# A change to a kernel

A Trainium2 kernel in raw Bass. Each change is traced through the code before it is run; then its result is given, and at the end why.

## The inputs

From the reference program:

~~~python
kernel_name = 'mk_recurrent_d4_jaxref_r8_50ad0c'
~~~

The reference program's inputs, by name, type and shape:

~~~text
L0_attn_x: float32 [8, 512, 128]
L0_attn_A: float32 [128]
L0_attn_B_w: float32 [128, 128]
L0_attn_Wo: float32 [128, 128]
L0_attn_bo: float32 [128]
L0_ffn_router_w: float32 [8, 128]
L0_ffn_w1: float32 [8, 128, 512]
L0_ffn_w2: float32 [8, 512, 128]
L1_attn_A: float32 [32]
L1_attn_B: float32 [32, 128]
L1_attn_C: float32 [128, 32]
L1_attn_D: float32 [128]
L1_ffn_Wp1: float32 [128, 128]
L1_ffn_bp1: float32 [128]
L1_ffn_Wp2: float32 [128, 8]
L1_ffn_bp2: float32 [8]
L1_ffn_W1: float32 [8, 128, 256]
L1_ffn_b1: float32 [8, 256]
L1_ffn_W2: float32 [8, 256, 128]
L1_ffn_b2: float32 [8, 128]
L1_ffn_Wo: float32 [128, 128]
L1_ffn_bo: float32 [128]
L2_attn_Wq: float32 [128, 128]
L2_attn_Wk: float32 [128, 32]
L2_attn_Wv: float32 [128, 32]
L2_attn_Wo: float32 [128, 128]
L2_ffn_gate_w: float32 [8, 128]
L2_ffn_gate_b: float32 [8]
L2_ffn_expert_w: float32 [8, 128, 128]
L2_ffn_expert_b: float32 [8, 128]
L3_attn_m1_in_w: float32 [128, 256]
L3_attn_m1_in_b: float32 [256]
L3_attn_m1_conv_w: float32 [128, 1, 4]
L3_attn_m1_conv_b: float32 [128]
L3_attn_m1_ssm_w: float32 [128, 32]
L3_attn_m1_ssm_b: float32 [32]
L3_attn_m1_A: float32 [32, 32]
L3_attn_m1_B: float32 [32]
L3_attn_m1_C: float32 [32]
L3_attn_m1_D: float32 [128]
L3_attn_m1_out_w: float32 [128, 128]
L3_attn_m1_out_b: float32 [128]
L3_attn_m2_in_w: float32 [128, 256]
L3_attn_m2_in_b: float32 [256]
L3_attn_m2_conv_w: float32 [128, 1, 4]
L3_attn_m2_conv_b: float32 [128]
L3_attn_m2_ssm_w: float32 [128, 32]
L3_attn_m2_ssm_b: float32 [32]
L3_attn_m2_A: float32 [32, 32]
L3_attn_m2_B: float32 [32]
L3_attn_m2_C: float32 [32]
L3_attn_m2_D: float32 [128]
L3_attn_m2_out_w: float32 [128, 128]
L3_attn_m2_out_b: float32 [128]
L3_attn_c1_w: float32 [64, 128, 3]
L3_attn_c1_b: float32 [64]
L3_attn_c4_w: float32 [64, 128, 1]
L3_attn_c5_w: float32 [128, 128, 3]
L3_attn_mem_p: float32 [32, 128]
L3_attn_mem_s: float32 [32, 128]
L3_attn_rp_w: float32 [128, 128]
L3_attn_rp_b: float32 [128]
L3_ffn_router_w: float32 [128, 8]
L3_ffn_wv: float32 [8, 128, 512]
L3_ffn_sv: float32 [8, 1, 512]
L3_ffn_w: float32 [8, 128, 512]
L3_ffn_s: float32 [8, 1, 512]
L3_ffn_w1: float32 [8, 512, 128]
L3_ffn_s1: float32 [8, 1, 128]
~~~

## The kernel

This version passes the check below. Parts that the changes do not touch are left out, as marked.

~~~python
from contextlib import ExitStack
import numpy as np
import concourse.bass as bass
from concourse import mybir
ALU = mybir.AluOpType
ACT = mybir.ActivationFunctionType
AX_X = mybir.AxisListType.X
F32 = mybir.dt.float32
F32R = mybir.dt.float32r
U32 = mybir.dt.uint32
P = 128
NB, T, D = 8, 512, 128
NQ = T // P
NE = 8
HC = 4
HEADS, HD, NG = 16, 8, 4
LN_EPS = 1e-5
SM_SCALE = float(1.0 / np.sqrt(np.float32(D)))
BN_SCALE = float(1.0 / np.float32(np.sqrt(1.0 + 1e-5)))
CH = T // 4
NLV = 9
# ... lines 22 to 28 stand in the diff
        self.place = {n: i for i, n in enumerate(names)}
        self.n = 0
    def one(self, name, lane=0):
        assert self.n % (len(self.place) * self.lanes) == self.place[name] * self.lanes + lane, name
        self.n += 1
        return self.sem, 1
    def at(self, name, rnd, lane=0):
        return self.sem, (rnd * len(self.place) + self.place[name]) * self.lanes + lane + 1
class Count:
    def __init__(self, sem):
        self.sem, self.n = sem, 0
    def one(self, by=1):
        self.n += by
        return self.sem, by
# ... lines 43 to 49 left out
def build(nc, a, out):
    V, A, PE, G, S = nc.vector, nc.scalar, nc.tensor, nc.gpsimd, nc.sync
    ctx = ExitStack()
    def sem(name):
        return ctx.enter_context(nc.semaphore(name))
    def sb(name, shape, dt=F32, c=ctx):
        return c.enter_context(nc.sbuf_tensor(name, shape, dt))
    bank = [ctx.enter_context(nc.psum_tensor(f"bank{i}", [P, T], F32)) for i in range(8)]
    def tt(o, x, y, op):
        return V.tensor_tensor(o, x, y, op)
    def ts(o, x, s1, s2, op0, op1=None):
        return V.tensor_scalar(o, x, s1, s2, op0, op1) if op1 is not None else V.tensor_scalar(o, x, s1, s2, op0)
    def stt(o, x, s, y, op0, op1):
        return V.scalar_tensor_tensor(out=o, in0=x, scalar=s, in1=y, op0=op0, op1=op1)
    def mm(o, l, r, start=True, stop=True):
        return PE.matmul(o, l, r, start=start, stop=stop)
    def fence(*events):
        for eng in (PE, V, A, G, S):
            for ev in events:
                eng.wait_ge(ev.sem, ev.n)
    X = sb("X", [P, NB * NQ, D])
    XNT = sb("XNT", [P, NB, T])
    ST = sb("ST", [P, NB, T])
    cv = sb("cv", [P, NCV])
# ... lines 74 to 87 stand in the diff
        M[n] = sb(n, list(s))
    def col(c, n=P):
        return cv[0:n, c:c + 1]
    def working(c, tag, names, ways):
        sets = []
        for k in range(ways):
            w = {n: sb(f"{n}_{k}_{tag}", [P, T], c=c) for n in names}
            for n, s in {"st": [P, NQ, 6], "mv": [P, NQ, 2], "rstd": [P, 2, NQ], "xn": [P, NQ, D],
                         "lg": [P, NQ, NE], "mx": [P, NQ, 8], "ixf": [P, NQ, 2], "sel": [P, NQ, NE],
                         "sel2": [P, NQ, NE], "ee": [P, NQ, NE], "zz": [P, 4, NQ], "w8": [P, NQ, NE]}.items():
                w[n] = sb(f"{n}_{k}_{tag}", s, c=c)
            w["ix"] = sb(f"ix_{k}_{tag}", [P, NQ, 8], U32, c=c)
# ... lines 100 to 105 stand in the diff
        return X[:, b * NQ:(b + 1) * NQ, :]
    def bn_stats(w, b):
        for q in range(NQ):
            last = V.bn_stats(w["st"][:, q, :], X[:, b * NQ + q, :])
        return last
    def bn_aggr(w):
        for q in range(NQ):
            last = V.bn_aggr(w["mv"][:, q, :], w["st"][:, q, :])
        return last
    def normed(w, b):
        for q in range(NQ):
            last = ts(w["xn"][:, q, :], X[:, b * NQ + q, :],
                      w["mv"][:, q, 0:1], w["rstd"][:, 1, q:q + 1], ALU.subtract, ALU.mult)
        return last
    def variance(w):
        return G.tensor_scalar(w["rstd"][:, 0, :], w["mv"][:, :, 1], LN_EPS, None, ALU.add)
    def rootinv(w):
        return G.tensor_tensor(w["rstd"][:, 1, :], w["rstd"][:, 0, :], expo[:], ALU.pow)
    def turned(dst, src):
        for q in range(NQ):
            last = PE.transpose(dst[:, q * P:(q + 1) * P], src(q), ident[:])
        return last
    def route(name, w, src, dst, bias=None, kind=""):
        lg, mx, ix, ixf, sel, sel2, ee, zz = (w[n] for n in ("lg", "mx", "ix", "ixf", "sel", "sel2", "ee", "zz"))
# ... lines 130 to 166 left out
    in_sem, w0_sem, w1_sem = Count(sem("loaded_in")), Count(sem("loaded_w0")), Count(sem("loaded_w1"))
    S.dma_start(X[:], a["x"].rearrange("b (q p) d -> p (b q) d", p=P)).then_inc(*in_sem.one(16))
    S.dma_start(cv[:], a["cv"]).then_inc(*in_sem.one(16))
    S.dma_start(ident[:], a["ident"]).then_inc(*in_sem.one(16))
    S.dma_start(iota[:], a["iota"].rearrange("p (q e) -> p q e", q=NQ)).then_inc(*in_sem.one(16))
    for n in ("l0_bw", "l0_rw", "l0_wo"):
        S.dma_start(M[n][:], a[n]).then_inc(*in_sem.one(16))
# ... lines 174 to 184 left out
    STEPS = T // NB
    bxs = sb("bxs", [P, 2, STEPS, NB], c=ph0)
    hs = sb("hs", [P, 2, STEPS, NB], c=ph0)
    h0 = sb("h0", [P, NB], c=ph0)
    ub = sb("ub", [P, NB], c=ph0)
# ... lines 190 to 205 stand in the diff
    pool0 = Events(sem("prep_pool"), ("var", "rstd"), 4)
    decay_sem, expo_sem = sem("decay_ready"), sem("expo_ready")
    chain_u, chain_h = sem("chain_u"), sem("chain_h")
    for eng in (PE, V, A, G):
        eng.wait_ge(*in_sem.now())
    def prep_pe():
        for r in range(2):
            for k in range(4):
                PE.wait_ge(*dve0.at("xn", r, k))
                if r:
                    PE.wait_ge(*act0.at("bxc", r - 1, k))
                turned(sets0[k]["B"][0], lambda q: sets0[k]["xn"][:, q, :]).then_inc(*pe0.one("xnT", k))
            for k in range(4):
                PE.wait_ge(*act0.at("xf", r, k))
                mm(sets0[k]["B"][0][:], M["l0_bw"][:], XNT[:, 4 * r + k, :]).then_inc(*pe0.one("bx", k))
            for k in range(4):
# ... lines 222 to 226 left out
                last.then_inc(*pe0.one("logits", k))
    def prep_act():
        A.wait_ge(decay_sem, 1)
        A.activation(decay[:, 1:2], decay[:, 0:1], ACT.Exp, scale=-1.0).then_inc(decay_sem, 1)
# ... lines 231 to 413 left out
                tt(x_tiles(4 * r + k), x_tiles(4 * r + k), tokens(w["sg"][:]), ALU.add).then_inc(*dve1.one("x", k))
# ... lines 415 to 419 left out
    for eng in (PE, V, A, G):
# ... lines 421 to 504 left out
    def l1_dve():
# ... lines 506 to 510 left out
        for r in range(2):
            lanes = [(k, sets1[k], 4 * r + k) for k in range(4)]
# ... lines 513 to 522 left out
                V.tensor_tensor_scan(w["t1"][0:32, :], ab[:], w["B"][1][0:32, :], 0.0, ALU.mult, ALU.add
                                     ).then_inc(*dve2.one("h", k))
# ... lines 525 to 567 left out
            for k, w, b in lanes:
                V.wait_ge(*pe2.at("f3", r, k))
                ts(w["t1"][:], w["B"][1][:], col(C_L1BO), 0.3, ALU.add, ALU.mult).then_inc(*dve2.one("f4", k))
            for k, w, b in lanes:
                V.wait_ge(*dve2.at("f4", r, k))
                tt(w["t1"][:], w["t1"][:], w["xf"][:], ALU.add).then_inc(*dve2.one("f5", k))
            for k, w, b in lanes:
                V.wait_ge(*act2.at("sg", r, k))
                tt(w["sT"][:], w["sT"][:], w["t1"][:], ALU.mult).then_inc(*dve2.one("p", k))
            for k, w, b in lanes:
                V.wait_ge(*pe2.at("pT", r, k))
                tt(x_tiles(b), x_tiles(b), tokens(w["B"][0][:]), ALU.add).then_inc(*dve2.one("x", k))
    def l1_pool():
        for r in range(2):
            for k in range(4):
                G.wait_ge(*dve2.at("aggr", r, k))
                variance(sets1[k]).then_inc(*pool2.one("var", k))
            for k in range(4):
                G.wait_ge(*pool2.at("var", r, k))
                rootinv(sets1[k]).then_inc(*pool2.one("rstd", k))
    l1_pe()
    l1_act()
    l1_dve()
    l1_pool()
    ph1.close()
    l1s.close()
# ... lines 594 to 898 stand in the diff
        S.dma_start(wt[:], a[n]).then_inc(*w3_sem.one(16))
    ph3 = ExitStack()
# ... lines 901 to 907 stand in the diff
    def mix2_pe():
# ... lines 909 to 914 stand in the diff
            for k, w, b in lanes:
                PE.wait_ge(*dve4.at("w", r, k))
                if r:
                    PE.wait_ge(*dve4.at("x", r - 1, k))
                for q in range(NQ):
                    last = PE.transpose(w["B"][0][0:NE, q * P:(q + 1) * P], w["w8"][:, q, :], ident[:])
                last.then_inc(*pe4.one("w8T", k))
            for k, w, b in lanes:
# ... lines 923 to 925 left out
                last.then_inc(*pe4.one("eb", k))
            for i in range(2 * NQ):
                q, h = divmod(i, 2)
                for k, w, b in lanes:
                    if i == 1:
                        PE.wait_ge(*act4.at("gt", r, k))
                    if i >= 2:
# ... lines 933 to 941 stand in the diff
            for k, w, b in lanes:
                A.wait_ge(*dve4.at("shift", r, k))
                A.activation(w["ee"][:], w["ee"][:], ACT.Exp).then_inc(*act4.one("exp", k))
            for k, w, b in lanes:
                A.wait_ge(*pe4.at("w8T", r, k))
                A.copy(w["w8T"][:], w["B"][0][0:NE, :]).then_inc(*act4.one("w8", k))
            for k, w, b in lanes:
                A.wait_ge(*pe4.at("eb", r, k))
                A.copy(w["gt"][:], w["B"][1][:]).then_inc(*act4.one("gt", k))
            for k, w, b in lanes:
                A.wait_ge(*dve4.at("a73", r, k))
                A.activation(w["sg"][:], w["gt"][:], ACT.Silu).then_inc(*act4.one("sg", k))
    def mix2_dve():
        steps = ROUTER["masked"]
        for r in range(2):
            lanes = [(k, sets3[k], 4 * r + k) for k in range(4)]
            for i, name in enumerate(steps):
                for k, w, b in lanes:
                    if name == "lg":
                        V.wait_ge(*pe4.at("logits", r, k))
                    else:
                        V.wait_ge(*dve4.at(steps[i - 1], r, k))
                    if name == "ps":
                        V.wait_ge(*act4.at("exp", r, k))
                    route(name, w, w["B"][1], w["w8"][:], M["l2_gb"][:].rearrange("p (q e) -> p q e", q=NQ)
                          ).then_inc(*dve4.one(name, k))
            for i in range(2 * NQ):
                q, h = divmod(i, 2)
                for e in range(4):
                    for k, w, b in lanes:
                        if e:
                            V.wait_ge(*dve4.at(f"a{i}{e - 1}", r, k))
                        else:
                            V.wait_ge(*pe4.at(f"e{i}", r, k))
                            if i == 0:
                                V.wait_ge(*act4.at("gt", r, k))
                            if h:
                                V.wait_ge(*dve4.at(f"a{i - 1}3", r, k))
                        gq = tokens(w["gt"][:])[:, q, :]
# ... lines 981 to 989 stand in the diff
    mix2_pe()
    mix2_act()
    mix2_dve()
    ph3.close()
# ... lines 994 to 1008 left out
    one = sb("one", [1, P], c=ph4)
# ... lines 1010 to 1042 left out
    for m in range(2):
        PE.wait_ge(*pw_dve.now())
        for s in range(4):
            for t in range(s, 4):
                src = ident[0:32, 0:32] if t == s else car[m][:, 32 * (t - s - 1):32 * (t - s)]
# ... lines 1048 to 1054 left out
    for eng in (PE, A, V):
        eng.wait_ge(*pw_dve.now())
    both = ("xs", "gate", "ssm", "e") + tuple(f"sh{k}" for k in range(7)) + ("h", "c", "o")
    pe5 = Events(sem("mixer_matmul"), ("xnT",) + tuple(f"{n}_{m}" for m in range(2) for n in both) + ("c14", "c5"))
    act5 = Events(sem("mixer_act"), ("xf", "pad_0", "gs_0", "u_0", "pad_1", "gs_1", "u_1"))
    both = ("cv0", "cv1", "cv2", "cv3", "hx", "he") + tuple(f"he{k}" for k in range(7)) + ("hf", "cu", "y", "x")
# ... lines 1061 to 1063 left out
    def mixer_pe(b):
# ... lines 1065 to 1068 left out
        for m in range(2):
            src = XNT[:, b, :] if m == 0 else w4["xres"][:]
# ... lines 1071 to 1132 left out
    def mixer_dve(b):
        t1, u, gs, xres = w4["t1"], w4["u"], w4["gs"], w4["xres"]
# ... lines 1135 to 1142 left out
        for m in range(2):
# ... lines 1144 to 1182 left out
            src, dst = (XNT[:, b, :], xres[:]) if m == 0 else (xres[:], cpad[:, 1:T + 1])
# ... lines 1184 to 1219 left out
        for _ in side:
# ... lines 1221 to 1227 left out
        for _ in side:
# ... lines 1229 to 1270 left out
        for _ in side:
# ... lines 1272 to 1292 left out
        for _ in side:
# ... lines 1294 to 1337 left out
        for _ in side:
# ... lines 1339 to 1343 left out
        tt(x_tiles(b), x_tiles(b), tokens(w5["sg"][:]), ALU.add).then_inc(x5, 1)
# ... lines 1345 to 1349 left out
        for _ in mixer_act(0):
# ... lines 1351 to 1360 left out
    def layer3_sp():
        scale_sp()
        for b in range(NB):
            S.wait_ge(x5, b + 1)
            S.dma_start(out[b].rearrange("(q p) d -> p q d", p=P), x_tiles(b)).then_inc(out_sem, 16)
        S.wait_ge(out_sem, 16 * NB)
# ... lines 1367 to 1373 left out
_OUT_SHAPE = (NB, T, D)
def _rope():
    inv = (1.0 / np.float32(10000.0) ** (np.arange(0, D, 2, dtype=np.float32) / np.float32(D))).astype(np.float32)
    ang = (np.arange(T, dtype=np.float32)[:, None] * inv[None, :]).astype(np.float32)
# ... lines 1378 to 1385 stand in the diff
    swk = np.arange(32).reshape(-1, 2)[:, ::-1].reshape(-1)
    z = np.zeros(P, np.float32)
    a = {"x": i["L0_attn_x"], "l0_wo": t(i["L0_attn_Wo"].T), "l0_bw": t(i["L0_attn_B_w"].T),
         "l0_rw": t(i["L0_ffn_router_w"].T)}
    cols = [i["L0_attn_A"], i["L0_attn_bo"], np.tile(i["L1_attn_A"], 4), i["L1_attn_D"], i["L1_ffn_bp1"],
            i["L1_ffn_bo"], np.concatenate([i["L3_attn_c1_b"], z[0:64]]), z]
    for m in ("m1", "m2"):
        g = lambda n: i[f"L3_attn_{m}_{n}"]
        cols += [g("in_b")[0:D], g("in_b")[D:], g("conv_b")] + [g("conv_w")[:, 0, k] for k in range(4)]
# ... lines 1395 to 1407 stand in the diff
    a["l1_wp1"], a["l1_wp2"], a["l1_wo"] = i["L1_ffn_Wp1"], i["L1_ffn_Wp2"], i["L1_ffn_Wo"]
    a["l1_bp2"] = np.tile(i["L1_ffn_bp2"], (P, 1))
    b1 = i["L1_ffn_b1"].reshape(NE, 2, P).transpose(2, 1, 0)
# ... lines 1411 to 1431 stand in the diff
    a["l3_rw"] = i["L3_ffn_router_w"]
    a["l3_wv"], a["l3_w"] = i["L3_ffn_wv"].transpose(1, 0, 2), i["L3_ffn_w"].transpose(1, 0, 2)
    a["l3_w1"] = i["L3_ffn_w1"].reshape(NE, HC, P, D).transpose(2, 0, 1, 3).reshape(P, NE, T)
    a["l3_sv"], a["l3_s"] = i["L3_ffn_sv"][:, 0, :], i["L3_ffn_s"][:, 0, :]
# ... lines 1436 to 1447 left out
~~~

## The check

Each version is built for the chip and then run in the instruction-level simulator with its race detector on. The run must end, and the outputs must be finite and agree with the reference within bounds. A version can fail by a data race, a semaphore race, a deadlock, NaN or inf, wrong values, a read of memory that it has not written, or a refusal by the build. The simulator fills memory that was never written with NaN and refuses most reads of bytes that still belong to an earlier tile.

## Change 1, to the kernel above

~~~diff
--- before.py
+++ after.py
@@ -22,7 +22,8 @@
 C_L0A, C_L0BO, C_L1A, C_L1D, C_BP1, C_L1BO, C_C1B = range(7)
 C_INX, C_ING, C_CVB, C_CVW, C_SSB, C_BV, C_DV, C_OB, C_CV = 0, 1, 2, 3, 7, 8, 9, 10, 11
 C_M = (8, 20)
-NCV = 32
+NCV = 34
+C_KLOW, C_KONE = 32, 33
 class Events:
     def __init__(self, sem, names, lanes=1):
         self.sem, self.lanes = sem, lanes
@@ -74,14 +75,13 @@
     ident = sb("ident", [P, P])
     iota = sb("iota", [P, NQ, NE])
     expo = sb("expo", [P, NQ])
-    wox = sb("wox", [P, NG, D])
     M = {}
     shapes = {"l0_bw": (P, D), "l0_rw": (P, NE), "l0_wo": (P, D),
               "l1_b": (P, 32), "l1_wp1": (P, P), "l1_wp2": (P, NE), "l1_wo": (P, D), "l1_c": (32, D),
               "l1_bias": (P, 3 * NE), "l1_bp2": (P, NE),
-              "l2_q": (P, 2 * D), "l2_k": (P, 64), "l2_v": (P, 32), "l2_gw": (P, NE), "l2_gb": (P, NQ * NE),
+              "l2_q": (P, 2 * D), "l2_k": (P, 2 * D), "l2_wo": (P, D), "l2_v": (P, 32), "l2_gw": (P, NE), "l2_gb": (P, NQ * NE),
               "l2_eb": (NE, D), "l2_w": (P, NE * D),
-              "den": (P, P), "l3_rw": (P, NE), "c5": (P, 3 * P), "c1": (P, 3 * 64), "c4": (P, 64),
+              "l3_rw": (P, NE), "c5": (P, 3 * P), "c1": (P, 3 * 64), "c4": (P, 64),
               "m1_in": (P, 2 * D), "m1_ssm": (P, 32), "m1_out": (P, D), "m1_A": (32, 64),
               "m2_in": (P, 2 * D), "m2_ssm": (P, 32), "m2_out": (P, D), "m2_A": (32, 64)}
     for n, s in shapes.items():
@@ -100,6 +100,9 @@
             w["B"] = bank[8 // ways * k:8 // ways * (k + 1)]
             sets.append(w)
         return sets
+    def pause(n):
+        for _ in range(n):
+            yield
     def tokens(ap):
         return ap.rearrange("p (q d) -> p q d", q=NQ)
     def x_tiles(b):
@@ -190,16 +193,10 @@
     sets0 = working(ph0, "l0", ("sg", "s"), 4)
     S.dma_start(WA[:], a["l0_w1"]).then_inc(*w0_sem.one(16))
     S.dma_start(WB[:], a["l0_w2"]).then_inc(*w0_sem.one(16))
-    wox_zero = sem("wox_zero")
-    V.memset(wox[:], 0.0).then_inc(wox_zero, 1)
     for n in shapes:
         if not n.startswith("l0"):
             S.dma_start(M[n][:], a[n]).then_inc(*w1_sem.one(16))
     S.dma_start(l1w[:], a["l1_w"]).then_inc(*w1_sem.one(16))
-    S.wait_ge(wox_zero, 1)
-    for r in range(4):
-        S.dma_start(wox[32 * r:32 * r + HD, :, :],
-                    a["l2_wo"].rearrange("(g r j) o -> r j g o", g=NG, r=4)[r]).then_inc(*w1_sem.one(16))
     pe0 = Events(sem("prep_matmul"), ("xnT", "bx", "logits"), 4)
     act0 = Events(sem("prep_act"), ("xf", "bxc", "exp"), 4)
     dve0 = Events(sem("prep_vector"), ("stats", "aggr", "xn") + ROUTER["renormed"], 4)
@@ -594,305 +591,279 @@
     fence(dve2)
     ph2 = ExitStack()
     cosq = sb("cosq", [P, 2, T], c=ph2)
-    cosk = sb("cosk", [32, 2, T], c=ph2)
-    selq = sb("selq", [P, NG, 2, P], F32R, c=ph2)
-    selk = sb("selk", [33, NG, 2, P], F32R, c=ph2)
-    negid = sb("negid", [P, P], F32R, c=ph2)
-    ao = sb("ao", [P, NG, T], c=ph2)
-    wl = working(ph2, "l2", ("t1", "t2", "t3", "a1", "a2"), 1)[0]
+    cosk = sb("cosk", [P, 2, T], c=ph2)
+    wl = working(ph2, "l2", ("q1", "q2", "q3", "k1", "k2", "k3", "od", "rb", "ao"), 1)[0]
     qhl = sb("qhl", [P, 2, T], F32R, c=ph2)
-    khl = sb("khl", [33, 2, T], F32R, c=ph2)
-    qmax = sb("qmax", [P, NQ, NG, P], F32R, c=ph2)
-    ex = sb("ex", [P, 4, T], c=ph2)
-    Qp = sb("Qp", [P, 2, 4, T], F32R, c=ph2)
-    Kp = sb("Kp", [P, 2, 4, T], F32R, c=ph2)
-    KS = [sb(f"KS_{k}", [P, NG, T], F32R, c=ph2) for k in range(2)]
-    QS = [sb(f"QS_{k}", [P, NG, T], F32R, c=ph2) for k in range(2)]
+    khi = sb("khi", [P, T], F32R, c=ph2)
+    qmax = sb("qmax", [P, 2, 4, 16], c=ph2)
+    nm = sb("nm", [16, 2, P], F32R, c=ph2)
+    ex = sb("ex", [P, 8, T], c=ph2)
+    O = sb("O", [P, 2, 4, T], c=ph2)
+    rc = sb("rc", [P, 2, 64], c=ph2)
+    QS = [sb(f"QS_{k}", [P, 4, T], F32R, c=ph2) for k in range(2)]
+    KS = [sb(f"KS_{k}", [P, T], F32R, c=ph2) for k in range(2)]
     VA = [sb(f"VA_{k}", [P, NQ, NG, 32], c=ph2) for k in range(2)]
+    den_d = nc.dram_tensor("den_d", [2, NG, 4 * T], F32, kind="Internal").ap()
+    rec_d = nc.dram_tensor("rec_d", [2, NG, 4 * T], F32, kind="Internal").ap()
     w2_sem = Count(sem("loaded_w2"))
-    ssel = ao[:].rearrange("p (c x) n -> p c (x n)", c=2)
     S.dma_start(cosq[:], a["rope_q"].rearrange("p (c n) -> p c n", c=2)).then_inc(*w2_sem.one(16))
     S.dma_start(cosk[:], a["rope_k"].rearrange("p (c n) -> p c n", c=2)).then_inc(*w2_sem.one(16))
-    S.dma_start(ssel[:, 0, :], a["selq"]).then_inc(*w2_sem.one(16))
-    S.dma_start(ssel[0:33, 1, :], a["selk"]).then_inc(*w2_sem.one(16))
     zeroed, attn_ready = sem("attn_zeroed"), sem("attn_ready")
-    V.memset(khl[32:33, :, :].bitcast(F32), 1.0)
-    for t in (qmax, Qp, Kp):
-        V.memset(t[:].bitcast(F32), 0.0)
+    for k in range(2):
+        V.memset(QS[k][:].bitcast(F32), 0.0)
     for k in range(2):
         last = V.memset(VA[k][:], 0.0)
     last.then_inc(zeroed, 1)
     V.wait_ge(zeroed, 1)
     for k in range(2):
-        V.memset(VA[k][:, :, :, HD:HD + 1], 1.0)
-    ts(negid[:], ident[:], -1.0, None, ALU.mult)
+        last = V.memset(VA[k][:, :, :, HD:HD + 1], 1.0)
+    last.then_inc(attn_ready, 1)
     V.wait_ge(*w2_sem.now())
-    V.tensor_copy(selq[:].rearrange("p g c n -> p (g c n)"), ssel[:, 0, :])
-    V.tensor_copy(selk[:].rearrange("p g c n -> p (g c n)"), ssel[0:33, 1, :]).then_inc(attn_ready, 1)
     for eng in (PE, A, V, G, S):
         eng.wait_ge(attn_ready, 1)
-    xnT_sem, qk_sem, v_sem, sel_sem, sc_sem, mrow_sem = (
-        sem(n) for n in ("at_xnT", "at_qk", "at_v", "at_sel", "at_scores", "at_mrow"))
-    se_sem, pv_sem, den_sem, wo_sem = (sem(n) for n in ("at_se", "at_pv", "at_den", "at_wo"))
-    xf_sem, va_sem, st_sem, qe_sem, ex_sem, o_sem, s_sem = (
-        sem(n) for n in ("at_xf", "at_va", "at_st", "at_qe", "at_ex", "at_o", "at_s"))
-    mx_sem, rec_sem, on_sem = (sem(n) for n in ("at_mx", "at_rec", "at_on"))
-    dve3 = Events(sem("at_vector"), ("stats", "aggr", "xn", "q1", "q2", "q3", "qhl", "k1", "k2", "k3", "khl"))
-    pool3 = Events(sem("at_pool"), ("var", "rstd"))
-    qp_sem = [sem(f"at_qp{k}") for k in range(2)]
-    kp_sem = [sem(f"at_kp{k}") for k in range(2)]
-    TILES = [(g, r, kt) for g in range(NG) for r in range(4) for kt in range(NQ)]
-    NT = len(TILES)
-    def pause(n):
-        for _ in range(n):
-            yield
-    def spread_at(b, g):
-        return 64 * (2 * b + g // 2 + 1)
-    def score_slots():
-        j = 0
-        for s in range(43):
-            k = (s + 1) * NT // 43
-            yield range(j, k)
-            j = k
-    def maxima_pe(b):
-        B, way = bank[4 * (b % 2):4 * (b % 2) + 4], b % 2
-        yield from pause(4)
-        PE.wait_ge(*dve3.at("xn", b))
-        turned(B[0], lambda q: wl["xn"][:, q, :]).then_inc(xnT_sem, 1)
-        yield
-        PE.wait_ge(xf_sem, b + 1)
-        mm(B[1][:], M["l2_q"][:, 0:P], XNT[:, b, :])
-        mm(B[2][:], M["l2_q"][:, P:2 * P], XNT[:, b, :]).then_inc(qk_sem, 1)
-        if b >= 2:
-            PE.wait_ge(s_sem, b - 1)
-        for q in range(NQ):
-            last = mm(B[3][:, q * 32:(q + 1) * 32], XNT[:, b, q * P:(q + 1) * P], M["l2_v"][:])
-        last.then_inc(v_sem, 1)
-        yield from pause(4)
-        PE.wait_ge(*dve3.at("q1", b))
-        mm(B[1][0:32, :], M["l2_k"][:, 0:32], XNT[:, b, :])
-        mm(B[2][0:32, :], M["l2_k"][:, 32:64], XNT[:, b, :]).then_inc(qk_sem, 1)
-        yield from pause(3)
-        PE.wait_ge(*dve3.at("khl", b))
-        PE.wait_ge(va_sem, b + 1)
-        k = 0
-        for g in range(NG):
-            for sel, hl, n in ((selq, qhl, P), (selk, khl, 33)):
-                if k >= 4:
-                    PE.wait_ge(st_sem, 8 * b + k - 3)
-                for c in range(2):
-                    last = mm(B[k % 4][:], sel[0:n, g, c, :], hl[0:n, c, :], start=(c == 0), stop=(c == 1))
-                last.then_inc(sel_sem, 1)
-                k += 1
-            yield
-        yield
-        for js in score_slots():
+    LEAD = 17
+    HALF = 32
+    TILES = HALF * 2
+    NH, NTILE = HALF * NB, TILES * NB
+    H0, H1 = -LEAD - 26, NH + LEAD + 20
+    OFF = {"xnT": -22, "q": -20, "qs": -18, "k": -16, "ks": -14, "v": -6, "m0": 9, "m1": 17, "m2": 25, "m3": 33,
+           "wo": LEAD + 50}
+    place = {nb: i for i, (h, nb) in enumerate(sorted(
+        (HALF * b + off, (n, b)) for n, off in OFF.items() for b in range(NB)))}
+    def batch_at(h, off):
+        b, rest = divmod(h + LEAD - off, HALF)
+        return b if rest == 0 and 0 <= b < NB else None
+    def pair_at(h):
+        return range(2 * h, 2 * h + 2) if 0 <= h < NH else range(0)
+    sc_bank, se_bank, pv_bank, misc = bank[0:3], bank[3:6], bank[6], bank[7]
+    sc_sem, se_sem, pv_sem, mx_sem, ex_sem, o_sem = (
+        sem(n) for n in ("at_scores", "at_se", "at_pv", "at_max", "at_exp", "at_o"))
+    made, taken = sem("misc_made"), sem("misc_taken")
+    dve3 = Events(sem("at_vector"), ("stats", "aggr", "xn"))
+    pool3 = Events(sem("at_pool"), ("var", "rstd", "q3", "qhi", "qlo", "k3", "khi", "khm", "ks"))
+    rec_sem, ao_sem = sem("at_rec"), sem("at_ao")
+    qs_load, qm_load, den_out, den_in, rec_out, rec_in, od_load = (
+        sem(n) for n in ("spread_q", "spread_max", "den_out", "den_in", "rec_out", "rec_in", "dense_o"))
+    def misc_taken(item, b):
+        return taken, place[item, b] + 1
+    def attention_pe():
+        def misc_at(h, item):
+            b = batch_at(h, OFF[item])
+            if b is not None and place[item, b]:
+                PE.wait_ge(taken, place[item, b])
+            return b
+        for h in range(H0, H1):
+            ns, js = pair_at(h), pair_at(h + LEAD)
+            for n in ns:
+                if n >= 3:
+                    PE.wait_ge(ex_sem, n - 2)
+                if n % 16 == 0:
+                    PE.wait_ge(qm_load, 16 * (n // 16 + 1))
             for j in js:
-                g, q, r = TILES[j][0], j // 4 % 4, j % 4
-                if j % 16 == 0:
-                    PE.wait_ge(qp_sem[g % 2], spread_at(b, g))
-                    PE.wait_ge(st_sem, 8 * (b + 1))
-                if j >= 4:
-                    PE.wait_ge(mx_sem, NT * b + j - 3)
-                mm(B[r][:], Qp[:, g % 2, r, q * P:(q + 1) * P], KS[way][:, g, :]).then_inc(sc_sem, 1)
-            yield
-        for g in range(NG):
-            if g == 0:
-                PE.wait_ge(mx_sem, NT * (b + 1))
-            for c in range(2):
-                mm(B[g][:], selq[:, g, c, :], qhl[:, c, :], start=(c == 0), stop=False)
-            for q in range(NQ):
-                last = mm(B[g][:, q * P:(q + 1) * P], qmax[:, q, g, :], negid[:], start=False, stop=(q == NQ - 1))
-            last.then_inc(mrow_sem, 1)
-            yield
-    def maxima_act(b):
-        B, way = bank[4 * (b % 2):4 * (b % 2) + 4], b % 2
-        yield from pause(4)
-        A.wait_ge(xnT_sem, b + 1)
-        A.copy(XNT[:, b, :], B[0][:]).then_inc(xf_sem, 1)
-        yield
-        A.wait_ge(v_sem, b + 1)
-        A.copy(VA[way][:, :, :, 0:HD],
-               B[3][:, 0:P].rearrange("p (q g d) -> p q g d", q=NQ, g=NG)).then_inc(va_sem, 1)
-        yield from pause(7)
-        k = 0
-        for g in range(NG):
-            for dst in (QS[way], KS[way]):
-                A.wait_ge(sel_sem, 8 * b + k + 1)
-                A.copy(dst[:, g, :], B[k % 4][:]).then_inc(st_sem, 1)
-                k += 1
-            yield
-        yield from pause(44)
-        for g in range(NG):
-            A.wait_ge(mrow_sem, 4 * b + g + 1)
-            A.copy(QS[way][:, g, :], B[g][:]).then_inc(qe_sem, 1)
-            yield
-    def maxima_dve(b):
-        B = bank[4 * (b % 2):4 * (b % 2) + 4]
-        t1, t2, t3 = wl["t1"], wl["t2"], wl["t3"]
-        bn_stats(wl, b).then_inc(*dve3.one("stats"))
-        yield
-        V.wait_ge(*dve3.at("stats", b))
-        bn_aggr(wl).then_inc(*dve3.one("aggr"))
-        yield from pause(2)
-        V.wait_ge(*pool3.at("rstd", b))
-        normed(wl, b).then_inc(*dve3.one("xn"))
-        yield from pause(3)
-        for i, (hl, tab, n, q) in enumerate(((qhl, cosq, P, "q"), (khl, cosk, 32, "k"))):
-            V.wait_ge(qk_sem, 2 * b + i + 1)
-            tt(t1[0:n, :], B[1][0:n, :], tab[:, 0, :], ALU.mult)
-            tt(t2[0:n, :], B[2][0:n, :], tab[:, 1, :], ALU.mult).then_inc(*dve3.one(q + "1"))
-            yield
-            V.wait_ge(*dve3.at(q + "1", b))
-            tt(t3[0:n, :], t1[0:n, :], t2[0:n, :], ALU.add).then_inc(*dve3.one(q + "2"))
-            V.wait_ge(*dve3.at(q + "2", b))
-            V.tensor_copy(hl[0:n, 0, :], t3[0:n, :]).then_inc(*dve3.one(q + "3"))
-            yield
-            V.wait_ge(*dve3.at(q + "3", b))
-            tt(hl[0:n, 1, :], t3[0:n, :], hl[0:n, 0, :].bitcast(F32), ALU.subtract).then_inc(*dve3.one(q + "hl"))
-            if q == "q":
-                yield from pause(1)
-        yield from pause(6)
-        for js in score_slots():
+                if j >= 3:
+                    PE.wait_ge(mx_sem, j - 2)
+                if j % TILES == 0:
+                    PE.wait_ge(qs_load, 192 * (j // TILES + 1))
+                    PE.wait_ge(*pool3.at("ks", j // TILES))
+            for n in ns:
+                b, r, kt, g = n // TILES, n // 16 % 4, n // 4 % 4, n % 4
+                rows = slice(32 * g, 32 * g + 32)
+                mm(se_bank[n % 3][:], KS[b % 2][rows, kt * P:(kt + 1) * P], QS[b % 2][rows, r, :]).then_inc(se_sem, 1)
             for j in js:
-                g, q, r = TILES[j][0], j // 4 % 4, j % 4
-                V.wait_ge(sc_sem, NT * b + j + 1)
-                V.tensor_reduce(qmax[:, q, g, 32 * r + 24:32 * r + 25], B[r][:], AX_X, ALU.max).then_inc(mx_sem, 1)
-            yield
-        yield from pause(4)
-    def maxima_pool(b):
-        G.wait_ge(*dve3.at("aggr", b))
-        variance(wl).then_inc(*pool3.one("var"))
-        G.wait_ge(*pool3.at("var", b))
-        rootinv(wl).then_inc(*pool3.one("rstd"))
-    def attend_pe(b, side):
-        B, way = bank[4 * (b % 2):4 * (b % 2) + 4], b % 2
-        def scores(n):
-            g, r, kt = TILES[n]
-            if n == 0:
-                PE.wait_ge(qe_sem, NG * (b + 1))
-            if n >= 2:
-                PE.wait_ge(ex_sem, NT * b + n - 1)
-            if r == 0 and kt == 0:
-                PE.wait_ge(kp_sem[g % 2], spread_at(b, g))
-            mm(B[n % 2][:], Kp[:, g % 2, r, kt * P:(kt + 1) * P], QS[way][:, g, :]).then_inc(se_sem, 1)
-        def denominator(g):
-            PE.wait_ge(o_sem, NG * b + g + 1)
-            if g >= 1:
-                PE.wait_ge(rec_sem, NG * b + g)
-            mm(B[3][:], M["den"][:], wl["a1"][:]).then_inc(den_sem, 1)
-        scores(0)
-        for n, (g, r, kt) in enumerate(TILES):
-            if n + 1 < NT:
-                scores(n + 1)
-            PE.wait_ge(ex_sem, NT * b + n + 1)
-            if r == 0 and kt == 0 and g >= 1:
-                PE.wait_ge(o_sem, NG * b + g)
-            mm(B[2][32 * r:32 * r + 32, :], VA[way][:, kt, g, :], ex[:, n % 4, :],
-               start=(kt == 0), stop=(kt == NQ - 1)).then_inc(pv_sem, 1)
-            if r == 0 and kt == 2 and g >= 1:
-                denominator(g - 1)
-            next(side, None)
-        denominator(NG - 1)
-        PE.wait_ge(on_sem, NG * (b + 1))
-        for g in range(NG):
-            last = mm(B[3][:], wox[:, g, :], ao[:, g, :], start=(g == 0), stop=(g == NG - 1))
-        last.then_inc(wo_sem, 1)
-    def attend_act(b, side):
-        B = bank[4 * (b % 2):4 * (b % 2) + 4]
-        def exponent(n):
-            A.wait_ge(se_sem, NT * b + n + 1)
-            if NT * b + n >= 4:
-                A.wait_ge(pv_sem, NT * b + n - 3)
-            A.activation(ex[:, n % 4, :], B[n % 2][:], ACT.Exp, scale=SM_SCALE).then_inc(ex_sem, 1)
-        exponent(0)
-        for n, (g, r, kt) in enumerate(TILES):
-            if n + 1 < NT:
-                exponent(n + 1)
-            if r == 3 and kt == NQ - 1:
-                A.wait_ge(pv_sem, NT * b + n + 1)
-                if NG * b + g >= 1:
-                    A.wait_ge(on_sem, NG * b + g)
-                A.copy(wl["a1"][:], B[2][:]).then_inc(o_sem, 1)
-            next(side, None)
-        A.wait_ge(wo_sem, b + 1)
-        A.copy(ST[:, b, :], B[3][:]).then_inc(s_sem, 1)
-    def attend_dve(b, side):
-        B = bank[4 * (b % 2):4 * (b % 2) + 4]
-        def invert(g):
-            V.wait_ge(den_sem, NG * b + g + 1)
-            if NG * b + g >= 1:
-                V.wait_ge(on_sem, NG * b + g)
-            V.reciprocal(wl["a2"][:], B[3][:]).then_inc(rec_sem, 1)
-        def divide(g):
-            V.wait_ge(rec_sem, NG * b + g + 1)
-            tt(ao[:, g, :], wl["a1"][:], wl["a2"][:], ALU.mult).then_inc(on_sem, 1)
-        for n, (g, r, kt) in enumerate(TILES):
-            if r == 0 and kt == 2 and g >= 1:
-                invert(g - 1)
-            if r == 1 and kt == 0 and g >= 1:
-                divide(g - 1)
-            next(side, None)
-        invert(NG - 1)
-        divide(NG - 1)
-    def spread(dst, src, g, done):
-        for r in range(4):
-            rows = slice(32 * r, 32 * r + 32)
-            S.dma_start(dst[rows, g % 2, r, :].bitcast(F32), src[rows, g, :].bitcast(F32)).then_inc(done[g % 2], 16)
-    def spread_q(b, g):
-        if g == 0:
-            S.wait_ge(st_sem, 8 * (b + 1))
-        if NG * b + g >= 2:
-            S.wait_ge(sc_sem, 16 * (NG * b + g - 1))
-        spread(Qp, QS[b % 2], g, qp_sem)
-    def spread_k(b, g):
-        if g == 0:
-            S.wait_ge(st_sem, 8 * (b + 1))
-        if NG * b + g >= 2:
-            S.wait_ge(se_sem, 16 * (NG * b + g - 1))
-        spread(Kp, KS[b % 2], g, kp_sem)
-    def attention_pe():
-        for _ in maxima_pe(0):
-            pass
-        for b in range(NB):
-            attend_pe(b, maxima_pe(b + 1) if b + 1 < NB else iter(()))
+                b, r, q, g = j // TILES, j // 16 % 4, j // 4 % 4, j % 4
+                rows = slice(32 * g, 32 * g + 24)
+                mm(sc_bank[j % 3][:], QS[b % 2][rows, r, q * P:(q + 1) * P], KS[b % 2][rows, :]).then_inc(sc_sem, 1)
+            s = (h - 3) // 2
+            if h % 2 and 0 <= s < 16 * NB:
+                b, kt = s // 16, s % 4
+                PE.wait_ge(ex_sem, 4 * (s + 1))
+                if kt == 0 and s >= 4:
+                    PE.wait_ge(o_sem, s // 4)
+                if s % 16 == 0:
+                    PE.wait_ge(*misc_taken("v", b))
+                for g in range(NG):
+                    mm(pv_bank[32 * g:32 * g + 32, :], VA[b % 2][:, kt, g, :], ex[:, (4 * s + g) % 8, :],
+                       start=(kt == 0), stop=(kt == NQ - 1)).then_inc(pv_sem, 1)
+            if (b := misc_at(h, "xnT")) is not None:
+                PE.wait_ge(*dve3.at("xn", b))
+                turned(misc, lambda q: wl["xn"][:, q, :]).then_inc(made, 1)
+            if (b := misc_at(h, "q")) is not None:
+                mm(misc[:], M["l2_q"][:, 0:P], XNT[:, b, :]).then_inc(made, 1)
+            if (b := misc_at(h, "qs")) is not None:
+                mm(misc[:], M["l2_q"][:, P:2 * P], XNT[:, b, :]).then_inc(made, 1)
+            if (b := misc_at(h, "k")) is not None:
+                mm(misc[:], M["l2_k"][:, 0:P], XNT[:, b, :]).then_inc(made, 1)
+            if (b := misc_at(h, "ks")) is not None:
+                mm(misc[:], M["l2_k"][:, P:2 * P], XNT[:, b, :]).then_inc(made, 1)
+            if (b := misc_at(h, "v")) is not None:
+                for q in range(NQ):
+                    last = mm(misc[:, q * 32:(q + 1) * 32], XNT[:, b, q * P:(q + 1) * P], M["l2_v"][:])
+                last.then_inc(made, 1)
+            for r in range(4):
+                if (b := misc_at(h, f"m{r}")) is not None:
+                    PE.wait_ge(mx_sem, TILES * b + 16 * (r + 1))
+                    PE.transpose(misc[0:16, 0:P], qmax[:, b % 2, r, :], ident[:]).then_inc(made, 1)
+            if (b := misc_at(h, "wo")) is not None:
+                PE.wait_ge(ao_sem, b + 1)
+                for q in range(NQ):
+                    last = mm(misc[:, q * D:(q + 1) * D], wl["ao"][:, q * P:(q + 1) * P], M["l2_wo"][:])
+                last.then_inc(made, 1)
     def attention_act():
-        for _ in maxima_act(0):
-            pass
-        for b in range(NB):
-            attend_act(b, maxima_act(b + 1) if b + 1 < NB else iter(()))
+        def misc_at(h, item):
+            b = batch_at(h, OFF[item])
+            if b is not None:
+                A.wait_ge(made, place[item, b] + 1)
+            return b
+        for h in range(H0, H1):
+            for n in pair_at(h):
+                A.wait_ge(se_sem, n + 1)
+                if n >= 8:
+                    A.wait_ge(pv_sem, n - 7)
+                A.activation(ex[:, n % 8, :], se_bank[n % 3][:], ACT.Exp, scale=SM_SCALE).then_inc(ex_sem, 1)
+            s = (h - 3) // 2
+            if h % 2 and s % 4 == 3 and 0 <= s < 16 * NB:
+                b, r = s // 16, s // 4 % 4
+                A.wait_ge(pv_sem, 4 * (s + 1))
+                if r == 0 and b >= 2:
+                    A.wait_ge(od_load, 64 * (b - 1))
+                    A.wait_ge(den_out, 16 * (b - 1))
+                A.copy(O[:, b % 2, r, :], pv_bank[:]).then_inc(o_sem, 1)
+            if (b := misc_at(h, "xnT")) is not None:
+                A.copy(XNT[:, b, :], misc[:]).then_inc(taken, 1)
+            if (b := misc_at(h, "v")) is not None:
+                if b >= 2:
+                    A.wait_ge(pv_sem, TILES * (b - 1))
+                A.copy(VA[b % 2][:, :, :, 0:HD], misc[:, 0:P].rearrange("p (q g d) -> p q g d", q=NQ, g=NG)
+                       ).then_inc(taken, 1)
+            for r in range(4):
+                if (b := misc_at(h, f"m{r}")) is not None:
+                    i = 4 * b + r
+                    if i >= 2:
+                        A.wait_ge(qm_load, 16 * (i - 1))
+                    A.activation(nm[:, i % 2, :], misc[0:16, 0:P], ACT.Identity, scale=-1.0).then_inc(taken, 1)
+            if (b := misc_at(h, "wo")) is not None:
+                A.copy(ST[:, b, :], misc[:]).then_inc(taken, 1)
     def attention_dve():
-        for _ in maxima_dve(0):
-            pass
-        for b in range(NB):
-            attend_dve(b, maxima_dve(b + 1) if b + 1 < NB else iter(()))
+        def misc_at(h, item):
+            b = batch_at(h, OFF[item])
+            if b is not None:
+                V.wait_ge(made, place[item, b] + 1)
+            return b
+        for h in range(H0, H1):
+            for j in pair_at(h + LEAD):
+                b, r, q, g = j // TILES, j // 16 % 4, j // 4 % 4, j % 4
+                V.wait_ge(sc_sem, j + 1)
+                V.tensor_reduce(qmax[:, b % 2, r, 4 * g + q:4 * g + q + 1], sc_bank[j % 3][:], AX_X, ALU.max
+                                ).then_inc(mx_sem, 1)
+            if (b := batch_at(h, -26)) is not None:
+                bn_stats(wl, b).then_inc(*dve3.one("stats"))
+            if (b := batch_at(h, -25)) is not None:
+                V.wait_ge(*dve3.at("stats", b))
+                bn_aggr(wl).then_inc(*dve3.one("aggr"))
+            if (b := batch_at(h, -23)) is not None:
+                V.wait_ge(*pool3.at("rstd", b))
+                normed(wl, b).then_inc(*dve3.one("xn"))
+            if (b := misc_at(h, "q")) is not None:
+                if b:
+                    V.wait_ge(*pool3.at("q3", b - 1))
+                tt(wl["q1"][:], misc[:], cosq[:, 0, :], ALU.mult).then_inc(taken, 1)
+            if (b := misc_at(h, "qs")) is not None:
+                tt(wl["q2"][:], misc[:], cosq[:, 1, :], ALU.mult).then_inc(taken, 1)
+            if (b := misc_at(h, "k")) is not None:
+                if b:
+                    V.wait_ge(*pool3.at("k3", b - 1))
+                stt(wl["k1"][:], misc[:], col(C_KONE), cosk[:, 0, :], ALU.add, ALU.mult).then_inc(taken, 1)
+            if (b := misc_at(h, "ks")) is not None:
+                tt(wl["k2"][:], misc[:], cosk[:, 1, :], ALU.mult).then_inc(taken, 1)
+            if (b := batch_at(h, LEAD + 41)) is not None:
+                V.wait_ge(den_in, 16 * (b + 1))
+                if b >= 2:
+                    V.wait_ge(rec_out, 16 * (b - 1))
+                V.reciprocal(rc[:, 1, :], rc[:, 0, :]).then_inc(rec_sem, 1)
     def attention_pool():
-        for b in range(NB):
-            maxima_pool(b)
+        for h in range(H0, H1):
+            if (b := batch_at(h, -24)) is not None:
+                G.wait_ge(*dve3.at("aggr", b))
+                variance(wl).then_inc(*pool3.one("var"))
+                G.wait_ge(*pool3.at("var", b))
+                rootinv(wl).then_inc(*pool3.one("rstd"))
+            if (b := batch_at(h, -17)) is not None:
+                G.wait_ge(*misc_taken("qs", b))
+                G.tensor_tensor(wl["q3"][:], wl["q1"][:], wl["q2"][:], ALU.add).then_inc(*pool3.one("q3"))
+                G.wait_ge(*pool3.at("q3", b))
+                if b:
+                    G.wait_ge(qs_load, 192 * b)
+                G.tensor_copy(qhl[:, 0, :], wl["q3"][:]).then_inc(*pool3.one("qhi"))
+                G.wait_ge(*pool3.at("qhi", b))
+                G.tensor_tensor(qhl[:, 1, :], wl["q3"][:], qhl[:, 0, :].bitcast(F32), ALU.subtract
+                                ).then_inc(*pool3.one("qlo"))
+            if (b := batch_at(h, -13)) is not None:
+                G.wait_ge(*misc_taken("ks", b))
+                G.tensor_tensor(wl["k3"][:], wl["k1"][:], wl["k2"][:], ALU.add).then_inc(*pool3.one("k3"))
+                G.wait_ge(*pool3.at("k3", b))
+                G.tensor_copy(khi[:], wl["k3"][:]).then_inc(*pool3.one("khi"))
+                G.wait_ge(*pool3.at("khi", b))
+                G.tensor_scalar(wl["k1"][:], khi[:].bitcast(F32), col(C_KLOW), None, ALU.mult
+                                ).then_inc(*pool3.one("khm"))
+                G.wait_ge(*pool3.at("khm", b))
+                if b >= 2:
+                    G.wait_ge(se_sem, TILES * (b - 1))
+                G.tensor_tensor(KS[b % 2][:], wl["k3"][:], wl["k1"][:], ALU.add).then_inc(*pool3.one("ks"))
+            if (b := batch_at(h, LEAD + 48)) is not None:
+                G.wait_ge(rec_in, 64 * (b + 1))
+                G.wait_ge(od_load, 64 * (b + 1))
+                if b:
+                    G.wait_ge(*misc_taken("wo", b - 1))
+                G.tensor_tensor(wl["ao"][:], wl["od"][:], wl["rb"][:], ALU.mult).then_inc(ao_sem, 1)
     def attention_sp():
-        for g in range(NG):
-            spread_q(0, g)
-        spread_k(0, 0)
-        for b in range(NB):
-            spread_k(b, 1)
-            if b + 1 < NB:
-                spread_q(b + 1, 0)
-                spread_q(b + 1, 1)
-            spread_k(b, 2)
-            if b + 1 < NB:
-                spread_q(b + 1, 2)
-            spread_k(b, 3)
-            if b + 1 < NB:
-                spread_q(b + 1, 3)
-                spread_k(b + 1, 0)
+        for h in range(H0, H1):
+            if (b := batch_at(h, -15)) is not None:
+                S.wait_ge(*pool3.at("qlo", b))
+                if b >= 2:
+                    S.wait_ge(se_sem, TILES * (b - 1))
+                for part, half in ((0, 0), (1, 1), (2, 0)):
+                    for g in range(NG):
+                        S.dma_start(QS[b % 2][32 * g + HD * part:32 * g + HD * (part + 1)].bitcast(F32)
+                                    .rearrange("d r n -> d (r n)"),
+                                    qhl[32 * g:32 * g + 32, half, :].bitcast(F32)).then_inc(qs_load, 16)
+            for r in range(4):
+                if (b := batch_at(h, OFF[f"m{r}"])) is not None:
+                    S.wait_ge(*misc_taken(f"m{r}", b))
+                    S.dma_start(QS[b % 2][24:P:32, r, :].bitcast(F32), nm[:, (4 * b + r) % 2, :].bitcast(F32)
+                                ).then_inc(qm_load, 16)
+            if (b := batch_at(h, LEAD + 34)) is not None:
+                S.wait_ge(o_sem, 4 * (b + 1))
+                if b >= 2:
+                    S.wait_ge(den_in, 16 * (b - 1))
+                if b:
+                    S.wait_ge(ao_sem, b)
+                S.dma_start(den_d[b % 2], O[HD:P:32, b % 2].rearrange("g r n -> g (r n)")).then_inc(den_out, 16)
+                for g in range(NG):
+                    S.dma_start(wl["od"][32 * g:32 * g + 32, :],
+                                O[32 * g:32 * g + HD, b % 2].rearrange("d r n -> d (r n)")).then_inc(od_load, 16)
+            if (b := batch_at(h, LEAD + 37)) is not None:
+                S.wait_ge(den_out, 16 * (b + 1))
+                if b:
+                    S.wait_ge(rec_sem, b)
+                S.dma_start(rc[:, 0, :], den_d[b % 2].rearrange("g (x n) -> (g x) n", n=64)).then_inc(den_in, 16)
+            if (b := batch_at(h, LEAD + 42)) is not None:
+                S.wait_ge(rec_sem, b + 1)
+                if b >= 2:
+                    S.wait_ge(rec_in, 64 * (b - 1))
+                S.dma_start(rec_d[b % 2].rearrange("g (x n) -> (g x) n", n=64), rc[:, 1, :]).then_inc(rec_out, 16)
+            if (b := batch_at(h, LEAD + 45)) is not None:
+                S.wait_ge(rec_out, 16 * (b + 1))
+                for g in range(NG):
+                    S.dma_start(wl["rb"][32 * g:32 * g + 32, :],
+                                rec_d[b % 2, g:g + 1].to_broadcast([HD, 4 * T])).then_inc(rec_in, 16)
     attention_pe()
     attention_act()
     attention_dve()
     attention_pool()
     attention_sp()
     ph2.close()
-    for eng in (PE, V, A, G, S):
-        eng.wait_ge(s_sem, NB)
+    for eng in (PE, A, V, G, S):
+        eng.wait_ge(*misc_taken("wo", NB - 1))
     W3 = [sb(n, [P, NE, T]) for n in ("wv", "w", "w1")]
     w3_sem = Count(sem("loaded_w3"))
     for wt, n in zip(W3, ("l3_wv", "l3_w", "l3_w1")):
@@ -901,7 +872,7 @@
     sets3 = working(ph3, "l3", ("sg", "gt"), 4)
     for k in range(4):
         sets3[k]["w8T"] = sb(f"w8T_{k}", [NE, T], c=ph3)
-    pe4 = Events(sem("mix2_matmul"), ("logits", "w8T", "eb") + tuple(f"e{k}" for k in range(8)) + ("sT",), 4)
+    pe4 = Events(sem("mix2_matmul"), ("logits", "w8T", "eb") + tuple(f"e{k}" for k in range(8)), 4)
     act4 = Events(sem("mix2_act"), ("exp", "w8", "gt", "sg"), 4)
     dve4 = Events(sem("mix2_vector"), ROUTER["masked"] + tuple(f"a{k}{e}" for k in range(8) for e in range(4))
                   + ("sx", "x"), 4)
@@ -909,6 +880,8 @@
         for r in range(2):
             lanes = [(k, sets3[k], 4 * r + k) for k in range(4)]
             for k, w, b in lanes:
+                if r:
+                    PE.wait_ge(*dve4.at("a73", r - 1, k))
                 for q in range(NQ):
                     last = mm(w["B"][1][:, q * NE:(q + 1) * NE], XNT[:, b, q * P:(q + 1) * P], M["l2_gw"][:])
                 last.then_inc(*pe4.one("logits", k))
@@ -933,9 +906,6 @@
                         PE.wait_ge(*dve4.at(f"a{i - 2}3", r, k))
                     mm(w["B"][h][:], XNT[:, b, q * P:(q + 1) * P], M["l2_w"][:, h * T:(h + 1) * T]
                        ).then_inc(*pe4.one(f"e{i}", k))
-            for k, w, b in lanes:
-                PE.wait_ge(*dve4.at("a73", r, k))
-                turned(w["B"][0], lambda q: ST[:, b, q * P:(q + 1) * P]).then_inc(*pe4.one("sT", k))
     def mix2_act():
         for r in range(2):
             lanes = [(k, sets3[k], 4 * r + k) for k in range(4)]
@@ -981,9 +951,8 @@
                         stt(gq, w["B"][h][:, e * D:(e + 1) * D], w["w8"][:, q, 4 * h + e:4 * h + e + 1], gq,
                             ALU.mult, ALU.add).then_inc(*dve4.one(f"a{i}{e}", k))
             for k, w, b in lanes:
-                V.wait_ge(*pe4.at("sT", r, k))
                 V.wait_ge(*act4.at("sg", r, k))
-                tt(w["sg"][:], w["sg"][:], w["B"][0][:], ALU.mult).then_inc(*dve4.one("sx", k))
+                tt(w["sg"][:], w["sg"][:], ST[:, b, :], ALU.mult).then_inc(*dve4.one("sx", k))
             for k, w, b in lanes:
                 V.wait_ge(*dve4.at("sx", r, k))
                 tt(x_tiles(b), x_tiles(b), tokens(w["sg"][:]), ALU.add).then_inc(*dve4.one("x", k))
@@ -1378,8 +1347,17 @@
     cos, sin = np.cos(ang).T, np.sin(ang).T
     c = np.repeat(cos, 2, axis=0)
     s = np.stack([-sin, sin], axis=1).reshape(D, T)
-    ck, sk = np.concatenate([c[0:HD]] * NG), np.concatenate([s[0:HD]] * NG)
-    return (np.concatenate([c, s], axis=1).astype(np.float32), np.concatenate([ck, sk], axis=1).astype(np.float32))
+    ck, sk = np.zeros((P, T), np.float32), np.zeros((P, T), np.float32)
+    for g in range(NG):
+        for part in range(3):
+            ck[32 * g + HD * part:32 * g + HD * (part + 1)] = c[0:HD]
+            sk[32 * g + HD * part:32 * g + HD * (part + 1)] = s[0:HD]
+        ck[32 * g + 24] = 1.0
+    rows = _dense_rows()
+    return (np.concatenate([c[rows], s[rows]], axis=1).astype(np.float32),
+            np.concatenate([ck, sk], axis=1).astype(np.float32))
+def _dense_rows():
+    return np.array([(4 * g + r) * HD + d for g in range(NG) for d in range(HD) for r in range(4)])
 def _lay_out(i):
     t = np.ascontiguousarray
     swap = np.arange(D).reshape(-1, 2)[:, ::-1].reshape(-1)
@@ -1395,13 +1373,11 @@
         cols += [np.tile(g("ssm_b"), 4), np.tile(g("B"), 4), g("D"), g("out_b"), np.tile(g("C"), 4)]
         a[f"{m}_in"], a[f"{m}_ssm"], a[f"{m}_out"] = g("in_w"), g("ssm_w"), g("out_w")
         a[f"{m}_A"] = np.concatenate([g("A"), g("A").T], axis=1)
-    a["cv"] = np.stack(cols, axis=1)
+    low, one = np.zeros((NG, 32), np.float32), np.zeros((NG, 32), np.float32)
+    low[:, 16:24], one[:, 24] = -1.0, 1.0
+    a["cv"] = np.stack(cols + [low.reshape(-1), one.reshape(-1)], axis=1)
     a["ident"] = np.eye(P, dtype=np.float32)
     a["iota"] = np.tile(np.arange(NE, dtype=np.float32), (P, NQ))
-    den = np.zeros((P, P), np.float32)
-    for r in range(4):
-        den[32 * r + HD, 32 * r:32 * r + 32] = 1.0
-    a["den"] = den
     a["l0_w1"] = i["L0_ffn_w1"].transpose(1, 0, 2)
     a["l0_w2"] = i["L0_ffn_w2"].reshape(NE, HC, P, D).transpose(2, 0, 1, 3).reshape(P, NE, T)
     a["l1_b"], a["l1_c"] = i["L1_attn_B"].T, i["L1_attn_C"].T
@@ -1411,21 +1387,17 @@
     a["l1_bias"] = np.concatenate([b1, i["L1_ffn_b2"].T[:, None, :]], axis=1).reshape(P, 3 * NE)
     w2 = i["L1_ffn_W2"].reshape(NE, 2, P, D).transpose(2, 0, 1, 3).reshape(P, NE, 2 * D)
     a["l1_w"] = np.concatenate([i["L1_ffn_W1"].transpose(1, 0, 2), w2], axis=2)
-    a["l2_q"] = np.concatenate([i["L2_attn_Wq"], i["L2_attn_Wq"][:, swap]], axis=1)
-    a["l2_k"] = np.concatenate([i["L2_attn_Wk"], i["L2_attn_Wk"][:, swk]], axis=1)
-    a["l2_v"], a["l2_wo"] = i["L2_attn_Wv"], i["L2_attn_Wo"]
+    rows = _dense_rows()
+    a["l2_q"] = np.concatenate([i["L2_attn_Wq"][:, rows], i["L2_attn_Wq"][:, swap[rows]]], axis=1)
+    wk = np.zeros((D, 2, NG, 32), np.float32)
+    for part in range(3):
+        wk[:, 0, :, HD * part:HD * (part + 1)] = i["L2_attn_Wk"].reshape(D, NG, HD)
+        wk[:, 1, :, HD * part:HD * (part + 1)] = i["L2_attn_Wk"][:, swk].reshape(D, NG, HD)
+    a["l2_k"] = wk.reshape(D, 2 * D)
+    a["l2_v"], a["l2_wo"] = i["L2_attn_Wv"], i["L2_attn_Wo"][rows]
     a["l2_gw"], a["l2_gb"] = i["L2_ffn_gate_w"].T, np.tile(i["L2_ffn_gate_b"], (P, NQ))
     a["l2_w"], a["l2_eb"] = i["L2_ffn_expert_w"].transpose(1, 0, 2).reshape(P, NE * D), i["L2_ffn_expert_b"]
     a["rope_q"], a["rope_k"] = _rope()
-    selq, selk = np.zeros((P, NG, 2, P), np.float32), np.zeros((33, NG, 2, P), np.float32)
-    for g in range(NG):
-        for r in range(4):
-            for d in range(HD):
-                for p in range(3):
-                    selq[32 * g + HD * r + d, g, int(p == 1), 32 * r + HD * p + d] = 1.0
-                    selk[HD * g + d, g, int(p == 2), 32 * r + HD * p + d] = 1.0
-            selk[32, g, 0, 32 * r + 24] = 1.0
-    a["selq"], a["selk"] = selq.reshape(P, -1), selk.reshape(33, -1)
     a["c1"] = i["L3_attn_c1_w"].transpose(1, 2, 0).reshape(P, 3 * 64)
     a["c4"] = i["L3_attn_c4_w"][:, :, 0].T
     a["c5"] = i["L3_attn_c5_w"].transpose(1, 2, 0).reshape(P, 3 * P)
~~~

### Trace

1. Hunks in order. (a) NCV goes to 34, with C_KLOW=32 and C_KONE=33. (b) `wox` and its load and semaphore go; `l2_k` becomes (P,256), `l2_wo` (P,128); `den` goes. (c) `pause` moves up. (d) Attention is rewritten: `sc_bank` = banks 0-2, `se_bank` = 3-5, `pv_bank` = 6, `misc` = 7; new `O`, `rc`, `nm`, `khi`, DRAM `den_d`/`rec_d`; semaphores `made`, `taken`, `qs_load`, `qm_load`, `den_*`, `rec_*`, `od_load`. (e) After it, engines wait only for `misc_taken("wo", 7)`. (f) mix2 drops `sT`, adds a wait on `a73`, reads `ST` directly. (g) Host: `_rope`, `_dense_rows`, `cv`, `l2_q`, `l2_k`, `l2_wo`.

2. Host indices. `cols` holds 8 + 2·12 = 32 entries, so `low` is 32 and `one` is 33, which matches. Dense row 32g+4d+r is head 4g+r, dim d. K columns are 32g+8·part+d. Both c and s are permuted by `rows`, Wq by `rows` and `swap[rows]`, Wo by `rows`. These agree.

3. Values in `KS`. Is the constant row built? Row 32g+24: the matmul gives 0, `stt` gives (0+1)·1 = 1, sin adds 0, `low` is 0, so KS=1. Rows 16:24: k3 − khi. Rows 0:16: k3 rounded to F32R. `QS` parts are qhi, qlo, qhi, so the products are qhi·khi + qlo·khi + qhi·klo. Rows 25:31 are 0 in KS, and memset in QS. Row 24 of QS is −max. All finite.

4. Spreads. `QS[32g+8part:+8]` as [8,2048] receives `qhl` [32,512]: partition 4d+r, n against d,(r n), the same order and 16384 elements. `QS[24:P:32, r]` [4,512] receives `nm` [16,128], row 4g+q: the same order. `od` and `rb` land at 32g+4d+r alike; `rc` partition 32g+x, 64 each, returns to the same layout. Partition steps sit in dim 0, as the Trainium skill's DMA rules ask. Whether the builder takes unequal shapes with equal counts is not shown.

5. `misc` order. Residues mod 32 of the offsets: 10,12,14,16,18,26,9,17,25,1,3, all distinct, so `place` is a strict order and follows h. The PE waits `taken >= place`, and the consumer waits `made >= place+1`; the chain is serial, so increments from A and V on `taken` cannot be confused. Place 0 is xnT of batch 0, at h=−39, with no wait.

6. Does any loop block? An item sits at h = 32b+off−17. First: stats at −43 = H0. PE h=0: n=0 needs `qm_load` 16, from m0 at h=−8; j=34,35 need `mx` 32,33. Middle, h=9: n=18 needs ex 16, made at h=7; s=3 needs ex 16, and A copies O after pv 16. Slot reuse: n=12 at h=6 needs pv 5, from s=1 at h=5. Last: wo of b=7 at h=274, below H1=293; s=127 at h=257. S for b: spread at 32b−32 needs se 64(b−1), issued by h=32b−33; output store LEAD+34 needs `o_sem` 4(b+1), made at h=32b+33 against 32b+34. Every dependency points to an earlier h, or earlier within one h. No cycle.

7. Can two DMAs in flight fill one count? The Trainium skill warns of exactly this. `qs_load`: batch b+1's twelve need qlo(b+1), which follows the Pool's wait for 192(b+1). Closed. `qm_load`: DMA i+1 needs m(i+1), transposed by the PE at h=8i, after that same h's `PE.wait_ge(qm_load, 16 * (n // 16 + 1))` for n=16i. The order inside the h body closes it; at i=0, m1 is at h=0 after the n=0 wait. `od_load`: batch b+1 waits `ao_sem` b+1, which follows the Pool's count wait. `den_out`, `rec_out`: S waits each full count before the next. `den_in`: next waits `rec_sem`. `rec_in`: next follows S's `ao_sem` wait.

8. `rc[:, 1, :]` is one buffer, yet V waits `rec_out` 16(b−1), which covers only b−2. Does the DMA of b−1 still read it? V also waits `den_in` 16(b+1); S issues that DMA at h=32b+37, after `S.wait_ge(rec_out, 16*b)` for batch b−1 at h=32b+13. Ordered through S.

9. `wl["k1"]`: V rewrites it after k3(b−1), but the Pool still writes khm and reads it for ks(b−1). V reaches k(b) at h=32b−33, having waited `sc_sem` for batch b−1 from h=32b−49; those matmuls follow `pool3.at("ks", b−1)`. Ordered. `q1`, `q2` are covered by q3(b−1). `rb` is rewritten after S's `ao_sem` wait at LEAD+34; `rec_d` and `den_d` parities are covered by `rec_in` and `den_in` of b−2.

10. `KS`/`QS` reuse waits `se_sem` 64(b−1); the score matmuls of b−2 stand earlier on the PE, and the Trainium skill states that matmuls complete in program order. `qmax[b%2]` rewriting follows `sc_sem`, behind m3(b−2). `VA` reuse waits pv 64(b−1). `O` reuse waits `od_load` and `den_out` of b−2.

11. PSUM. The four pv groups in bank 6 use quadrants 32g with start at kt=0; the skill makes zero regions per bank and quadrant, so they do not clear each other. Row tiles at 0/32/64/96 rotate over three banks, with `mx` or `ex` waits before reuse. The Pool touches no PSUM: its operands, q1,q2,k1,k2,khi,od,rb among them, are all in SBUF. V's `stt` has one PSUM input.

12. First reads. `attn_ready` follows the QS and VA memsets on V's in-order queue; cosq/cosk are read only by V, after `w2_sem`. VA column 8 is 1, so O row 32g+8 holds the denominator. The wait covering `l2_*` weights is in left-out lines.

13. Exit. wo(7) follows ao(7), hence rec_in, od_load, rec_sem; m3(7) followed mx 512; all ex and o copies precede it on A. W3 loads over ph2 are ordered. Space: ph2 falls from about 124 to about 92 KiB.

14. mix2. `ST[:, b, :]` is now [query, (q d)], from ao chunkᵀ·Wo, matching `tokens`. Logits of r=1 go into B[1], last read by a73 of r=0: wait present. `sg` of r=1 follows a73 of r=1, behind V's x of r=0.

15. No fault was found. The riskiest access is V's rewrite of `k1` and of `rc[:,1]`, ordered only transitively by the `sc_sem` and `den_in` waits. The remaining doubt is the builder's acceptance of reshaping DMAs. The forecast is a pass.

Verdict before the run: it passes the check (chance of passing: 82 in 100).

### Result

The version passed the check. It also gave the right result on a Trainium2 chip.

## Why change 1 passed

A near version failed with a data race:

~~~text
PsumBankConflict: PSUM bank conflict (core 0): DVE READ(bank1) and the earlier PE WRITE(bank1) both use PSUM bank 1, partitions 0-31, and nothing orders them: the earlier instruction is PE instruction #3308 and engine DVE is only synchronized with PE instructions through #3301.
Prior Instruction I-13223 :  PE Matmult out=[dt.float32@bank1_set+24:[[512, 128], [1, 8]]] in=[dt.float32@l2_gw_set:[[8, 128], [1, 8]], dt.float32@XNT_set+2432:[[4096, 128], [1, 128]]] start_tensor_calc=True stop_tensor_calc=True tile_size=(128, 128) tile_position=(0, 0)  update:S[mix2_matmul]++1
[cut]
~~~

From that version to this one:

~~~diff
--- before.py
+++ after.py
@@ -881,4 +881,6 @@
             lanes = [(k, sets3[k], 4 * r + k) for k in range(4)]
             for k, w, b in lanes:
+                if r:
+                    PE.wait_ge(*dve4.at("a73", r - 1, k))
                 for q in range(NQ):
                     last = mm(w["B"][1][:, q * NE:(q + 1) * NE], XNT[:, b, q * P:(q + 1) * P], M["l2_gw"][:])
~~~

In mix2, lane k's `w["B"][1]` is written by the next round's router matmuls while V may still be reading expert products from it.

The old order came from `PE.wait_ge(*dve4.at("a73", r, k))` ahead of the `sT` transposes. The change removes both and feeds `ST[:, b, :]` straight to V. In this version the added `PE.wait_ge(*dve4.at("a73", r - 1, k))` stands before the logits. a73 is the last V read of B[1] in a round (i = 7, e = 3), so the bank is free. B[0] is held by the `dve4.at("x", r - 1, k)` wait.

The near version lacks only that wait. Its message names a PE write at bank1+24 from `XNT_set+2432`: 2432 = 4·512 + 3·128, so b = 4, q = 3, which is r = 1, k = 0. DVE was synchronized with PE only through #3301, and the write is #3308. The DVE read is likely one of the round 0 reads a70 to a73; the message does not name it.

The message states the rule for nothing ordering two engines on one bank and partitions. The PSUM page adds that the chip raises an error and does not arbitrate.

The trace in hindsight. The forecast was right. Step 14 decided it: B[1] is "last read by a73 of r=0: wait present", which is the very line that the near version lacks. Step 15 ranked `k1` and `rc[:,1]` as riskiest and left this bank out.

Step 13 is false in "from about 124 to about 92 KiB": the printed shapes give 132,736 bytes (129.6 KiB) before and 95,360 bytes (93.1 KiB) after; the conclusion that space shrinks stands.

The recounted places, offsets and semaphore values of steps 2 and 5 to 10 agree with the code. Step 12 rested on left-out lines for the weight wait. The pass settles the doubt of steps 4 and 15: the builder accepts the reshaping DMAs.

To carry over. When a change removes a matmul or transpose stage together with its wait, check whether that wait also kept the next round's PSUM writes behind another engine's last read of the same bank.
